# A change to a kernel

A Trainium2 kernel in Tile. Each change is traced through the code before it is run; then its result is given, and at the end why.

## The inputs

The reference program's inputs, by name, type and shape:

~~~text
x: float32 [4, 512, 512]
ctx_2048: float32 [4, 1024, 512]
mask_BxS2_bk0: bool [4, 1024]
g_xattn: float32 [2]
g_ffn: float32 [2]
L0_ffn_router_w: float32 [8, 512]
L0_ffn_wg: float32 [8, 512, 512]
L0_ffn_wu: float32 [8, 512, 512]
L0_ffn_wd: float32 [8, 512, 512]
L1_xattn_Wq: float32 [512, 512]
L1_xattn_bq: float32 [512]
L1_xattn_Wk: float32 [512, 512]
L1_xattn_bk: float32 [512]
L1_xattn_Wv: float32 [512, 512]
L1_xattn_bv: float32 [512]
L1_xattn_Wo: float32 [512, 512]
L1_xattn_bo: float32 [512]
L1_ffn_w1: float32 [8, 512, 2048]
L1_ffn_b1: float32 [8, 2048]
L1_ffn_w2: float32 [8, 2048, 512]
L1_ffn_b2: float32 [8, 512]
~~~

## The kernel

This version passes the check below. Parts that the changes do not touch are left out, as marked.

~~~python
from contextlib import ExitStack
import concourse.bass as bass
import concourse.tile as tile
from concourse import mybir
from concourse.masks import make_identity
from concourse._compat import with_exitstack
FP = mybir.dt.float32
BF = mybir.dt.bfloat16
F8 = mybir.dt.float8e4
U8 = mybir.dt.uint8
U32 = mybir.dt.uint32
AF = mybir.ActivationFunctionType
ALU = mybir.AluOpType
AX = mybir.AxisListType
PSUM = bass.MemoryType.PSUM
P = 128
MAGIC = 12582912.0
NEG = -1.0e30
LN_EPS = 1e-5
Q_EPS = 1e-5
@with_exitstack
def flamingo_kernel(
# ... lines 23 to 47 left out
):
    nc = tc.nc
    B, S, D = x.shape
    M = mem.shape[1]
    E = wgT.shape[0]
    F = w1.shape[2]
    NT = S // P
    NK = D // P
    NM = M // P
    NF = F // P
    NH = 16
    HD = D // NH
    CAP = S // E
    HALF = 512
    def pool(stack, name, bufs=1, side=None, space=None):
        kw = {"name": name, "bufs": bufs}
        if side is not None:
            kw["side"] = side
        if space is not None:
            kw["space"] = space
        return stack.enter_context(tc.tile_pool(**kw))
    const = pool(ctx, "const")
    xpool = pool(ctx, "xres")
    ident = const.tile([P, P], FP, tag="ident", name="ident")
    make_identity(nc, ident)
    ident_bf = const.tile([P, P], BF, tag="ident_bf", name="ident_bf")
    nc.vector.tensor_copy(ident_bf, ident)
    ones = const.tile([P, P], FP, tag="ones", name="ones")
    nc.gpsimd.memset(ones, 1.0)
    magic = const.tile([P, 1], FP, tag="magic", name="magic")
    nc.gpsimd.memset(magic, MAGIC)
    iota_e = const.tile([P, E], FP, tag="iota_e", name="iota_e")
# ... lines 80 to 82 left out
    for b in range(B):
        xt = xpool.tile([P, NT, D], FP, tag=f"x{b}", name=f"x{b}")
        xs.append(xt)
    gates = const.tile([P, 4], FP, tag="gates", name="gates")
    graw = const.tile([P, 4], FP, tag="graw", name="graw")
# ... lines 88 to 91 left out
    rT = const.tile([P, NK, E], FP, tag="rT", name="rT")
    nc.gpsimd.dma_start(out=rT, in_=routerT.rearrange("(k p) e -> p k e", p=P))
    bq_t = const.tile([P, NK], FP, tag="bq", name="bq_t")
    nc.gpsimd.dma_start(out=bq_t, in_=bq)
    bk_t = const.tile([P, NK], FP, tag="bk", name="bk_t")
    nc.gpsimd.dma_start(out=bk_t, in_=bk)
    bv_t = const.tile([P, NK], FP, tag="bv", name="bv_t")
    nc.gpsimd.dma_start(out=bv_t, in_=bv)
    bo_t = const.tile([P, D], FP, tag="bo", name="bo_t")
    nc.gpsimd.dma_start(out=bo_t, in_=bo.to_broadcast([P, D]))
    b1_t = const.tile([P, E, NF], FP, tag="b1", name="b1_t")
    nc.gpsimd.dma_start(out=b1_t, in_=b1)
    eps_c = const.tile([P, 1], FP, tag="eps_c", name="eps_c")
# ... lines 105 to 107 left out
    def ln_part(b, j, tag):
        if j == 0:
            mv_of[b] = stat.tile([P, NT, 2], FP, tag="mv", name=f"mv_{tag}_{b}", bufs=6)
        bn = stat.tile([P, 6], FP, tag="bn", name=f"bn_{tag}_{b}_{j}")
        nc.vector.bn_stats(bn, xs[b][:, j, :])
        nc.vector.bn_aggr(mv_of[b][:, j, :], bn)
    def tables(var, w, tag):
        lv = stat.tile([P, w], FP, tag=f"lv{w}", name=f"lv_{tag}")
        nc.scalar.activation(lv, var, AF.Ln, bias=eps_c)
        r0 = stat.tile([P, w], FP, tag=f"r0{w}", name=f"r0_{tag}", bufs=4)
        nc.scalar.activation(r0, lv, AF.Exp, scale=-0.5)
        return r0
    def newton(var, r0, w, tag, eng):
        ve = stat.tile([P, w], FP, tag=f"ve{w}", name=f"ve_{tag}")
        eng.tensor_scalar(ve, var, LN_EPS, None, ALU.add)
        q1 = stat.tile([P, w], FP, tag=f"q1{w}", name=f"q1_{tag}")
        q2 = stat.tile([P, w], FP, tag=f"q2{w}", name=f"q2_{tag}")
        rstd = stat.tile([P, w], FP, tag=f"rstd{w}", name=f"rstd_{tag}", bufs=6)
        if w == 1:
            eng.tensor_scalar(q1, r0, r0, ve, ALU.mult, ALU.mult)
        else:
            q0 = stat.tile([P, w], FP, tag=f"q0{w}", name=f"q0_{tag}")
# ... lines 130 to 134 left out
    def rsqrt(var, w, tag, eng):
        return newton(var, tables(var, w, tag), w, tag, eng)
    def ln_stats(b, tag, eng):
        mv = mv_of.pop(b)
        return mv[:, :, 0], rsqrt(mv[:, :, 1], NT, f"{tag}_{b}", eng)
    def normalise(dst, b, j, mean, rstd):
        nc.vector.tensor_scalar(
            dst, xs[b][:, j, :], mean, rstd, ALU.subtract, ALU.mult
        )
    def evacuate(i, dst, src):
        if i % 2:
            nc.vector.tensor_copy(dst, src)
        else:
            nc.scalar.copy(dst, src)
    ET = mybir.EngineType
    NQ = B * NT
    NS = NQ + E - 1
    RW = 2 * D + 4
    ROOM = NQ * P
# ... lines 154 to 159 left out
    wmean = sortp.tile([P, 3, E], FP, tag="wmean", name="wmean")
    oh_all = sortp.tile([P, NQ, E], BF, tag="oh_all", name="oh_all")
    rank_all = sortp.tile([P, NQ], FP, tag="rank_all", name="rank_all")
    ws_all = sortp.tile([P, 2, NS], FP, tag="ws_all", name="ws_all")
    widx = sortp.tile([P, NS], U32, tag="widx", name="widx")
    ridx = sortp.tile([P, NS], U32, tag="ridx", name="ridx")
    pos = const.tile([P, NQ], U32, tag="pos", name="pos")
    earlier = sortp.tile([P, P], BF, tag="earlier", name="earlier")
# ... lines 168 to 172 left out
    ones_b = sortp.tile([P, P], BF, tag="ones_b", name="ones_b")
    nc.gpsimd.memset(ones_b, 1.0)
    room_e = sortp.tile([P, E], FP, tag="room_e", name="room_e")
    for e in range(E):
        nc.gpsimd.memset(room_e[:, e : e + 1], float(e * ROOM))
    lane = sortp.tile([P, 1], FP, tag="lane", name="lane")
# ... lines 179 to 182 left out
    cnt = sortp.tile([P, E], FP, tag="cnt", name="cnt")
    first = sortp.tile([P, NS], FP, tag="first", name="first")
# ... lines 185 to 188 left out
    first_lane = sortp.tile([P, NS], FP, tag="first_lane", name="first_lane")
# ... lines 190 to 193 left out
    upto = sortp.tile([P, E, E], FP, tag="upto", name="upto")
# ... lines 195 to 197 left out
    eps_t = sortp.tile([P, 1], FP, tag="eps", name="eps_t")
    nc.gpsimd.memset(eps_t, LN_EPS)
    def place_of(n):
        return (n // NT + 1) % B, n % NT
    back_of = {}
    def fetch_row(back, b, j):
        t = ((b - 1) % B) * NT + j
        nc.gpsimd.indirect_dma_start(
            out=back, out_offset=None, in_=y_d[:, :],
            in_offset=bass.IndirectOffsetOnAxis(ap=pos[:, t : t + 1], axis=0),
        )
        back_of[b, j] = back
    def add_row(b, j, eng):
        xt = xs[b][:, j, :]
        eng.tensor_tensor(xt, xt, back_of.pop((b, j)), ALU.add)
    row_stats = {}
    def row_0(j):
        add_row(0, j, nc.vector)
        bn = stat.tile([P, 6], FP, tag="bn", name=f"bn_r_{j}")
        nc.vector.bn_stats(bn, xs[0][:, j, :])
        mv = stat.tile([P, 2], FP, tag="mv1", name=f"mv_r_{j}", bufs=4)
        nc.vector.bn_aggr(mv, bn)
        row_stats[j] = mv, tables(mv[:, 1:2], 1, f"r_{j}")
# ... lines 221 to 225 left out
    w3_all = w3p.tile([P, 4, NK * D], FP, tag="w3", name="w3_all")
    def ln_tile(n, tag):
        b, j = place_of(n)
        bn = sst.tile([P, 6], FP, tag="bn", name=f"bn_{tag}_{n}")
        nc.vector.bn_stats(bn, xs[b][:, j, :])
        mv = sst.tile([P, 2], FP, tag="mv1", name=f"mv_{tag}_{n}")
        nc.vector.bn_aggr(mv, bn)
        ve = sst.tile([P, 1], FP, tag="ve1", name=f"ve_{tag}_{n}")
        nc.vector.tensor_scalar(ve, mv[:, 1:2], LN_EPS, None, ALU.add)
        lv = sst.tile([P, 1], FP, tag="lv1", name=f"lv_{tag}_{n}")
        nc.scalar.activation(lv, mv[:, 1:2], AF.Ln, bias=eps_t)
        r0 = sst.tile([P, 1], FP, tag="r01", name=f"r0_{tag}_{n}")
        nc.scalar.activation(r0, lv, AF.Exp, scale=-0.5)
        q0 = sst.tile([P, 1], FP, tag="q01", name=f"q0_{tag}_{n}")
        nc.vector.tensor_scalar(q0, r0, r0, ve, ALU.mult, ALU.mult)
        q1 = sst.tile([P, 1], FP, tag="q11", name=f"q1_{tag}_{n}")
        nc.vector.tensor_scalar(q1, q0, -0.5, 1.5, ALU.mult, ALU.add)
        rstd = sst.tile([P, 1], FP, tag=f"rs1{tag}", name=f"rstd_{tag}_{n}", bufs=4)
        nc.vector.tensor_scalar(rstd, q1, r0, None, ALU.mult)
        return mv, rstd
    def normalise_tile(dst, n, mv, rstd):
        b, j = place_of(n)
        nc.vector.tensor_scalar(
            dst, xs[b][:, j, :], mv[:, 0:1], rstd, ALU.subtract, ALU.mult
        )
    with ExitStack() as st:
        rawp = pool(st, "raw")
        wk = pool(st, "a_work", bufs=2)
        ps_s = pool(st, "a_ps_s", bufs=1, space=PSUM)
        ps_p = pool(st, "a_ps_p", bufs=2, space=PSUM)
        ps_1 = pool(st, "a_ps_1", bufs=1, space=PSUM)
# ... lines 257 to 259 left out
        scale0 = 1.0 / float(D) ** 0.5
        mem_of, raw_of, asum_of, xn_of, xnT_of, pr_of, prT_of, s_of = (
            {}, {}, {}, {}, {}, {}, {}, {}
        )
        oh_sum = None
        proj = {}
        def load_x(p):
            b = place_of(p * NT)[0]
            nc.sync.dma_start(out=xs[b], in_=x[b].rearrange("(t p) d -> p t d", p=P))
        def load_memT(p):
            b = place_of(p * NT)[0]
            t = (memc if p % 2 else memp).tile(
                [P, NK, M], FP, tag="memT", name=f"memT_{b}", bufs=1
            )
            nc.sync.dma_start(out=t, in_=memT[b].rearrange("(k p) m -> p k m", p=P))
            mk8 = wk.tile([P, M], U8, tag="mk8", name=f"mk8_{b}", bufs=1)
            nc.sync.dma_start(out=mk8, in_=mask[b : b + 1, :].to_broadcast([P, M]))
            mem_of[p] = [t, None, mk8, None, None]
        def load_first():
# ... lines 279 to 282 left out
            mk8 = wk.tile([P, M], U8, tag="mk8", name=f"mk8_{b}", bufs=1)
            nc.scalar.dma_start(out=mk8, in_=mask[b : b + 1, :].to_broadcast([P, M]))
            t = memp.tile([P, NK, M], FP, tag="memT", name=f"memT_{b}", bufs=1)
            m = memp.tile([P, NM, D], FP, tag="mem", name=f"mem_{b}")
            nc.sync.dma_start(out=xs[b][:, 0, :], in_=x_0[:, 0, :])
            for h in range(M // HALF):
                for k in range(0, NK, 2):
                    nc.sync.dma_start(
                        out=t[:, k : k + 2, bass.ts(h, HALF)],
                        in_=memT_0[:, k : k + 2, bass.ts(h, HALF)],
                    )
                nc.sync.dma_start(
# ... lines 295 to 300 left out
        def load_mem(p):
            b = place_of(p * NT)[0]
            t = memp.tile([P, NM, D], FP, tag="mem", name=f"mem_{b}")
            nc.sync.dma_start(out=t, in_=mem[b].rearrange("(c p) d -> p c d", p=P))
            mem_of[p][1] = t
        def set_mask(p):
            mk8 = mem_of[p][2]
            bias = wk.tile([P, M], FP, tag="mbias", name=f"mbias_{p}")
            nc.vector.tensor_scalar(bias, mk8, -1.0, -NEG / scale0, ALU.add, ALU.mult)
            mem_of[p][3] = bias
        def set_valid(p):
            valid = sst.tile([P, 1], FP, tag="valid", name=f"valid_{p}")
            nc.vector.tensor_reduce(valid, mem_of[p][2], AX.X, ALU.max)
            gv = sst.tile([P, 1], FP, tag="gv", name=f"gv_{p}")
            nc.vector.tensor_tensor(gv, valid, gate_x0, ALU.mult)
            mem_of[p][4] = gv
# ... lines 317 to 330 left out
        def weight_sum(q):
            asum = sst.tile([P, 1], FP, tag="asum", name=f"asum_{q}")
            junk = rawp.tile([P, NK * D], BF, tag="junk", name=f"junk_{q}", bufs=1)
            nc.scalar.activation(junk, raw_of[q], AF.Abs, accum_out=asum)
            asum_of[q] = asum
        def weight_scale(q):
            e, k = divmod(q, 3)
            tot = ps_1.tile([P, 512], FP, tag="tot", name=f"tot_{q}")
# ... lines 339 to 345 left out
            sw = sst.tile([P, 1], FP, tag="sw", name=f"sw_{q}")
# ... lines 347 to 350 left out
        def weight_store(q):
            e, k = divmod(q, 3)
            t = rawp.tile([P, NK * D], F8, tag="tern", name=f"t_{q}", bufs=3)
            nc.scalar.activation(t, raw_of.pop(q), AF.Copy, bias=-MAGIC, saturate=False)
            nc.scalar.dma_start(
                out=tern_d[bass.ts(e, P), bass.ts(k, NK * D)], in_=t.bitcast(U8)
            )
        def prepare(n):
            mv, rstd = ln_tile(n, "a")
            xn = wk.tile([P, D], FP, tag="xn", name=f"a_xn_{n}")
            normalise_tile(xn, n, mv, rstd)
            xn_of[n] = xn
        def turn_x(n):
            xn = xn_of.pop(n)
            tp = ps_1.tile([P, NK, P], FP, tag="tpx", name=f"a_tp_{n}")
            for k in range(NK):
                nc.tensor.transpose(tp[:, k, :], xn[:, bass.ts(k, P)], ident)
            xnT = wk.tile([P, NK, P], FP, tag="xnT", name=f"a_xnT_{n}")
            nc.scalar.copy(xnT, tp)
            xnT_of[n] = xnT
        def scores(n):
            xnT, memT_t = xnT_of.pop(n), mem_of[n // NT][0]
            s_ps = ps_s.tile([P, M], FP, tag="s", name=f"a_s_{n}")
            for h in range(M // HALF):
                for k in range(NK):
                    nc.tensor.matmul(
                        s_ps[:, bass.ts(h, HALF)], lhsT=xnT[:, k, :],
                        rhs=memT_t[:, k, bass.ts(h, HALF)],
                        start=(k == 0), stop=(k == NK - 1),
                    )
            s_of[n] = s_ps
        def softmax(n):
            bias = mem_of[n // NT][3]
            pr = wk.tile([P, M], FP, tag="pr", name=f"a_pr_{n}")
            mx = sst.tile([P, 1], FP, tag="mx", name=f"a_mx_{n}")
            nc.vector.tensor_tensor_reduce(
                out=pr, in0=s_of.pop(n), in1=bias, scale=scale0, scalar=-3.0e38,
                op0=ALU.add, op1=ALU.max, accum_out=mx,
            )
            nmx = sst.tile([P, 1], FP, tag="nmx", name=f"a_nmx_{n}")
            nc.vector.tensor_scalar(nmx, mx, -1.0, None, ALU.mult)
            rs = sst.tile([P, 1], FP, tag="rs", name=f"a_rs_{n}")
            nc.scalar.activation(pr, pr, AF.Exp, bias=nmx, accum_out=rs)
            pr_of[n] = pr, rs
        def turn_p(n):
            pr = pr_of[n][0]
            prT = wk.tile([P, NM, P], FP, tag="prT", name=f"a_prT_{n}")
            for h in range(NM // 4):
                tp = ps_p.tile([P, 4, P], FP, tag="tp", name=f"a_tp2_{n}_{h}")
                for c in range(4):
                    nc.tensor.transpose(tp[:, c, :], pr[:, bass.ts(h * 4 + c, P)], ident)
                nc.scalar.copy(prT[:, bass.ts(h, 4), :], tp)
            prT_of[n] = prT
        def readout(n, between=None):
            prT, mem_t = prT_of.pop(n), mem_of[n // NT][1]
            o_ps = ps_1.tile([P, D], FP, tag="o", name=f"a_o_{n}")
            for c in range(NM):
                nc.tensor.matmul(
                    o_ps, lhsT=prT[:, c, :], rhs=mem_t[:, c, :],
                    start=(c == 0), stop=(c == NM - 1),
                )
                if between is not None:
                    between(c)
            return o_ps
        def finish(n, o_ps):
            b, j = place_of(n)
            rr = sst.tile([P, 1], FP, tag="rr", name=f"a_rr_{n}")
            nc.vector.reciprocal(rr, pr_of.pop(n)[1])
            co = sst.tile([P, 1], FP, tag="co", name=f"a_co_{n}")
            nc.vector.tensor_tensor(co, rr, mem_of[n // NT][4], ALU.mult)
            nc.vector.scalar_tensor_tensor(
                xs[b][:, j, :], o_ps, co, xs[b][:, j, :], ALU.mult, ALU.add
            )
        def early_keys(ps, h, ks=range(NK)):
            for k in ks:
                nc.tensor.matmul(
                    ps[:, bass.ts(h, HALF)], lhsT=proj["k"][:, k, 0:P],
                    rhs=mem_of[B - 1][0][:, k, bass.ts(h, HALF)],
                    start=(k == 0), stop=(k == NK - 1),
                )
        route_of = {}
        def route_1(n):
            mv, rstd = ln_tile(n, "b")
            xn = wk.tile([P, D], FP, tag="bxn", name=f"b_xn_{n}")
            normalise_tile(xn, n, mv, rstd)
            am = sst.tile([P, 1], FP, tag="am", name=f"b_am_{n}")
            nc.vector.tensor_reduce(am, xn, AX.X, ALU.max, apply_absolute_value=True)
            route_of[n] = xn, am
        def route_2(n):
            xn, am = route_of[n]
            tp = ps_1.tile([P, NK, P], FP, tag="tpx", name=f"b_tp_{n}")
            for k in range(NK):
                nc.tensor.transpose(tp[:, k, :], xn[:, bass.ts(k, P)], ident)
            xnT = wk.tile([P, NK, P], FP, tag="bxnT", name=f"b_xnT_{n}", bufs=1)
            nc.scalar.copy(xnT, tp)
            amc = sst.tile([P, 1], FP, tag="amc", name=f"b_amc_{n}")
            nc.vector.tensor_scalar(amc, am, Q_EPS, None, ALU.max)
            ra = sst.tile([P, 1], FP, tag="ra", name=f"b_ra_{n}")
            nc.vector.reciprocal(ra, amc)
            sx = sst.tile([P, 1], FP, tag="sx", name=f"b_sx_{n}")
            nc.vector.tensor_scalar(sx, ra, 127.0, None, ALU.mult)
            row = wk.tile([P, RW], U8, tag="row", name=f"b_row_{n}", bufs=3)
# ... lines 453 to 456 left out
            rx = sst.tile([P, 1], FP, tag="rx", name=f"b_rx_{n}")
# ... lines 458 to 462 left out
        def route_3(n):
            xnT, row = route_of[n]
            lg_ps = ps_1.tile([P, 512], FP, tag="lg", name=f"b_lgp_{n}")
# ... lines 466 to 470 left out
            lg = sst.tile([P, E], FP, tag="lg", name=f"b_lg_{n}")
            nc.vector.tensor_copy(lg, lg_ps[:, 0:E])
            m8 = sst.tile([P, 8], FP, tag="m8", name=f"b_m8_{n}")
            nc.vector.max(m8, lg)
            i8 = sst.tile([P, 8], U32, tag="i8", name=f"b_i8_{n}")
            nc.vector.max_index(i8, m8, lg)
            idx = sst.tile([P, 1], FP, tag="idx", name=f"b_idx_{n}")
            nc.vector.tensor_copy(idx, i8[:, 0:1])
            nc.vector.tensor_scalar(oh_all[:, n, :], iota_e, idx, None, ALU.is_equal)
        def route_4(n):
            nonlocal oh_sum
            oh = oh_all[:, n, :]
            rk_ps = ps_1.tile([P, 512], FP, tag="lg", name=f"b_rkp_{n}")
# ... lines 484 to 495 left out
            else:
                total = sst.tile([P, E], BF, tag="oh_sum", name=f"b_ohsum_{n}")
                if n:
                    nc.gpsimd.tensor_tensor(total, oh_sum, oh, ALU.add)
                else:
                    nc.gpsimd.tensor_copy(total, oh)
                oh_sum = total
            mine = sst.tile([P, E], FP, tag="mine", name=f"b_mine_{n}")
            nc.vector.tensor_tensor(mine, rk_ps[:, 0:E], oh, ALU.mult)
            nc.vector.tensor_reduce(rank_all[:, n : n + 1], mine, AX.X, ALU.add)
            place = sst.tile([P, E], FP, tag="place", name=f"b_place_{n}")
            nc.vector.tensor_tensor(place, room_e, oh, ALU.mult)
            plc = sst.tile([P, 1], FP, tag="plc", name=f"b_plc_{n}")
            nc.vector.tensor_reduce(plc, place, AX.X, ALU.add)
            to = sst.tile([P, 1], U32, tag="to", name=f"b_to_{n}")
            nc.vector.tensor_tensor(to, plc, rank_all[:, n : n + 1], ALU.add)
# ... lines 512 to 516 left out
        NWT = 3 * E
        def some_weights(h):
            q = h - 2
            if 0 <= q < NWT:
                weight_store(q)
            if 4 <= q + 4 < NWT + 4:
                weight_load(q + 4)
            if 0 <= q + 1 < NWT:
                weight_scale(q + 1)
            if 0 <= q + 2 < NWT:
                weight_sum(q + 2)
# ... lines 528 to 534 left out
        for n in range(-2, NQ):
# ... lines 536 to 551 left out
            if n + 3 < NQ:
                prepare(n + 3)
            if n >= 0 and n % 4 != 3:
                some_weights(h)
                h += 1
# ... lines 557 to 564 left out
            if 0 <= n - 2 < NQ:
                route_4(n - 2)
            if n >= -1 and (n + 5) % NT == 0 and n + 5 < NQ:
                load_x((n + 5) // NT)
                load_memT((n + 5) // NT)
                load_mem((n + 5) // NT)
            if n >= 0 and (n + 4) % NT == 0 and n + 4 < NQ:
                set_mask((n + 4) // NT)
            if n >= 0 and (n + 3) % NT == 0 and n + 3 < NQ:
                set_valid((n + 3) // NT)
        n = NQ - 1
        def between(c):
            if c == 0:
                route_3(n - 2)
            elif c == 4:
                route_2(n - 1)
                route_4(n - 2)
            elif c == 5:
                route_3(n - 1)
        finish(n, readout(n, between))
        route_1(n)
        k0_ps = ps_s.tile([P, M], FP, tag="s", name="c_k_0")
# ... lines 587 to 593 left out
        kT_all = memp.tile([P, NK, M], FP, tag="mem", name="c_kT")
        v_all = memp.tile([P, NM, D], FP, tag="memT", name="c_v", bufs=1)
        acc_all = memp.tile([P, 4, 2, S], FP, tag="mem", name="c_acc")
# ... lines 597 to 599 left out
    with ExitStack() as st:
        wk = pool(st, "b_work", bufs=2)
        wt_p = pool(st, "b_wt", bufs=3)
        ps_1 = pool(st, "b_ps_1", bufs=1, space=PSUM)
# ... lines 604 to 607 left out
        def small(shape, tag, dt=FP):
            return sortp.tile(shape, dt, tag=tag, name=f"b_{tag}")
        def per_tile(v):
            return v.unsqueeze(1).to_broadcast([P, NS, v.shape[-1]])
        def keys_0(o, n, ps, ks=range(NK)):
            for k in ks:
                nc.tensor.matmul(
                    ps, lhsT=wk_t[:, k, bass.ts(o, P)],
                    rhs=memT_of[0][:, k, bass.ts(n, HALF)],
                    start=(k == 0), stop=(k == NK - 1),
                )
            if k == NK - 1:
                nc.scalar.activation(
                    kT_all[:, o, bass.ts(n, HALF)], ps, AF.Identity, bias=bk_t[:, o : o + 1]
                )
        def values_0(c, ps):
            for k in range(NK):
                nc.tensor.matmul(
                    ps, lhsT=memT_of[0][:, k, bass.ts(c, P)], rhs=wv_t[:, k, :],
                    start=(k == 0), stop=(k == NK - 1),
                )
            nc.scalar.copy(v_all[:, c, :], ps)
        def bank(tag, name):
            return ps_g.tile([P, D], FP, tag=tag, name=f"c_{name}")
# ... lines 632 to 634 left out
        def fetch(i):
            row = wk.tile([P, RW], U8, tag="row", name=f"b_row_{i}", bufs=4)
            nc.gpsimd.indirect_dma_start(
                out=row[:, :], out_offset=None, in_=rows_d[:, :],
                in_offset=bass.IndirectOffsetOnAxis(ap=ridx[:, i : i + 1], axis=0),
            )
            row_of[i] = row
        def fetch_w(i):
            wt = wt_p.tile([P, 3 * NK * D], U8, tag="wt", name=f"b_wt_{i}", bufs=6)
            nc.gpsimd.indirect_dma_start(
                out=wt[:, :], out_offset=None, in_=tern_d[:, :],
                in_offset=bass.IndirectOffsetOnAxis(ap=widx[:, i : i + 1], axis=0),
            )
            wt_of[i] = wt.bitcast(F8).rearrange("p (k c f) -> p k c f", k=3, c=NK)
# ... lines 649 to 697 left out
        def turn(src, tag, i, copy):
            tp = ps_1.tile([P, NK, P], BF, tag=f"t{tag[0]}", name=f"b_tp_{tag}_{i}")
            for k in range(NK):
                nc.tensor.transpose(tp[:, k, :], src[:, bass.ts(k, P)], ident_bf)
            dst = wk.tile([P, NK, P], BF, tag=tag, name=f"b_{tag}_{i}")
            copy(dst, tp)
            return dst
        def up(i):
            xT, w = xT_of.pop(i), wt_of[i]
            gu = []
            for m in range(2):
                ps = ps_g.tile([P, D], FP, tag=f"g{m}", name=f"b_g{m}_{i}")
                for k in range(NK):
                    nc.tensor.matmul(
                        ps, lhsT=xT[:, k, :], rhs=w[:, m, k, :],
                        start=(k == 0), stop=(k == NK - 1),
                    )
                gu.append(ps)
            gu_of[i] = gu
        def scales(i):
            c1 = sst.tile([P, 1], FP, tag="c1", name=f"b_c1_{i}", bufs=4)
            nc.gpsimd.tensor_tensor(
                c1, row_of[i][:, 2 * D : RW].bitcast(FP), ws_all[:, 0, i : i + 1], ALU.mult
            )
            c_of[i] = c1
        def square(i):
            r = wk.tile([P, D], FP, tag="r", name=f"b_r_{i}")
            nc.scalar.activation(r, gu_of[i][0], AF.Relu)
            nc.scalar.activation(r, r, AF.Square)
            h_of[i] = r
        def gate(i):
            r = h_of[i]
            h = wk.tile([P, D], FP, tag="h", name=f"b_h_{i}", bufs=3)
            nc.vector.tensor_tensor(h, gu_of.pop(i)[1], r, ALU.mult)
            hm = sst.tile([P, 1], FP, tag="hm", name=f"b_hm_{i}")
            nc.vector.tensor_reduce(hm, h, AX.X, ALU.max, apply_absolute_value=True)
            c1 = c_of.pop(i)
            hc = sst.tile([P, 1], FP, tag="hc", name=f"b_hc_{i}")
            nc.vector.tensor_scalar(hc, hm, c1, Q_EPS, ALU.mult, ALU.max)
            rh = sst.tile([P, 1], FP, tag="rh", name=f"b_rh_{i}")
            nc.vector.reciprocal(rh, hc)
            kh = sst.tile([P, 1], FP, tag="kh", name=f"b_kh_{i}", bufs=4)
            nc.vector.tensor_scalar(kh, rh, 127.0, c1, ALU.mult, ALU.mult)
            cg = sst.tile([P, 1], FP, tag="cg", name=f"b_cg_{i}", bufs=6)
            nc.gpsimd.tensor_tensor(cg, hc, ws_all[:, 1, i : i + 1], ALU.mult)
            h_of[i], cg_of[i] = (h, kh), cg
        def whole_1(i):
            h, kh = h_of[i]
            nc.scalar.activation(h, h, AF.Identity, bias=magic, scale=kh)
        def whole_2(i):
            h, _ = h_of.pop(i)
            hi = wk.tile([P, D], BF, tag="hi", name=f"b_hi_{i}", bufs=3)
            nc.vector.tensor_scalar(hi, h, -MAGIC, 127.0, ALU.add, ALU.min)
            hi_of[i] = hi
        def down(i, hT):
            y_ps = ps_g.tile([P, D], FP, tag="y", name=f"b_y_{i}")
            w = wt_of.pop(i)
            for k in range(NK):
                nc.tensor.matmul(
                    y_ps, lhsT=hT[:, k, :], rhs=w[:, 2, k, :],
                    start=(k == 0), stop=(k == NK - 1),
                )
            y_of[i] = y_ps
        def store_y(i):
            y = wk.tile([P, D], FP, tag="y", name=f"b_ys_{i}", bufs=3)
            nc.scalar.activation(y, y_of.pop(i), AF.Copy, scale=cg_of.pop(i))
            nc.sync.dma_start(out=y_d[bass.ts(i, P), :], in_=y)
# ... lines 765 to 785 left out
        for i in range(-1, NS + 4):
# ... lines 787 to 801 left out
            if i + 1 < NS:
                row = row_of[i + 1][:, 0 : 2 * D].bitcast(BF)
                xT_of[i + 1] = turn(row, "xT", i + 1, nc.scalar.copy)
                if i == -1:
                    keys_0(1, 1, k_1b, range(2, NK))
# ... lines 807 to 812 left out
        for j in range(NT):
            back = wk.tile([P, D], FP, tag="y" if j < 3 else "h", name=f"b_back_{j}", bufs=3)
# ... lines 815 to 822 left out
    with ExitStack() as st:
        big = pool(st, "c_big")
        wk = pool(st, "c_work", bufs=2)
        ps_s = ps_t = pool(st, "c_ps_r", bufs=7, space=PSUM)
        ps_o = pool(st, "c_ps_o", bufs=1, space=PSUM)
        scale1 = 1.0 / float(HD) ** 0.5
        EB = 9
        ET = mybir.EngineType
# ... lines 831 to 833 left out
        NG = B * NK
        U = 16
        AHEAD = 21
        LAG = 4
        ones_bf = big.tile([P, P], BF, tag="ones_bf", name="c_ones_bf")
        nc.gpsimd.memset(ones_bf, 1.0)
        pieces = []
        for i in range(2):
            t = big.tile([P, NT, 4, HD], BF, tag=f"pc{i}", name=f"c_pc_{i}")
            nc.gpsimd.memset(t, 0.0)
            pieces.append(t)
        kT_of = {g: kT_all[:, g % NK, :] for g in range(NG)}
        qT_of, oT_of = {}, {}
        mxn_of, mT_of, e_of, acc_of, ou_of, rec_of = {}, {}, {}, {}, {}, {}
        stats_of, xn_of, xnT_of = {}, {}, {}
        o_bank = ps_o.tile([P, S], FP, tag="o", name="c_o")
        def load_memory(b):
            t = memc.tile([P, NK, M], FP, tag="memT", name=f"c_memT_{b}", bufs=1)
            nc.sync.dma_start(out=t, in_=memT[b].rearrange("(k p) m -> p k m", p=P))
            memT_of[b] = t
        def normalise_q(b, j, mean=None, rstd=None):
            if j == 0:
                xnT_of[b] = [
                    big.tile([P, 2, S], FP, tag="e", name=f"c_xnT_{b}_{i}", bufs=EB)
                    for i in range(2)
                ]
            xn_of[b, j] = wk.tile([P, D], FP, tag="xn", name=f"c_xn_{b}_{j}")
            if mean is None:
                mean, rstd = (v[:, j : j + 1] for v in stats_of[b])
            normalise(xn_of[b, j], b, j, mean, rstd)
        def turn_q(b, j):
            xn = xn_of.pop((b, j))
            tp = ps_s.tile([P, 4, P], FP, tag="s", name=f"c_tpx_{b}_{j}")
            for k in range(NK):
                nc.tensor.transpose(tp[:, k, :], xn[:, bass.ts(k, P)], ident)
            for i in range(2):
                evacuate(i, xnT_of[b][i][:, :, bass.ts(j, P)], tp[:, 2 * i : 2 * i + 2, :])
        def project_q(b):
            xnT = xnT_of.pop(b)
            for o in range(NK):
                ps = ps_s.tile([P, 512], FP, tag="s", name=f"c_q_{b}_{o}")
                for k in range(NK):
                    nc.tensor.matmul(
                        ps, lhsT=wq_t[:, k, bass.ts(o, P)], rhs=xnT[k // 2][:, k % 2, :],
                        start=(k == 0), stop=(k == NK - 1),
                    )
                qT = big.tile([P, S], FP, tag="qT", name=f"c_qT_{b}_{o}", bufs=6)
                nc.vector.tensor_scalar(
                    qT, ps, bq_t[:, o : o + 1], scale1, ALU.add, ALU.mult
                )
                qT_of[b * NK + o] = qT
        open_of = {}
        def part(h):
            return range(NK) if h is None else range(2 * h, 2 * h + 2)
        def project_k(g, n, h=None):
            b, o = divmod(g, NK)
            if h != 1:
                open_of["k", g, n] = ps_s.tile([P, 512], FP, tag="s", name=f"c_k_{g}_{n}")
            ps = open_of["k", g, n]
            for k in part(h):
                nc.tensor.matmul(
                    ps, lhsT=wk_t[:, k, bass.ts(o, P)],
                    rhs=memT_of[b][:, k, bass.ts(n, HALF)],
                    start=(k == 0), stop=(k == NK - 1),
                )
            if h == 0:
                return
            del open_of["k", g, n]
            nc.scalar.activation(
                kT_of[g][:, bass.ts(n, HALF)], ps, AF.Identity, bias=bk_t[:, o : o + 1]
            )
        def project_v(b, c, h=None):
            if h != 1:
                open_of["v", b, c] = ps_s.tile([P, 512], FP, tag="s", name=f"c_vp_{b}_{c}")
            ps = open_of["v", b, c]
            for k in part(h):
                nc.tensor.matmul(
                    ps, lhsT=memT_of[b][:, k, bass.ts(c, P)], rhs=wv_t[:, k, :],
                    start=(k == 0), stop=(k == NK - 1),
                )
            if h == 0:
                return
            del open_of["v", b, c]
            nc.scalar.copy(v_all[:, c, :], ps)
        def project_out(b):
            for j in range(NT):
                ps = ps_s.tile([P, 512], FP, tag="s", name=f"c_out_{b}_{j}")
                for o in range(NK):
                    nc.tensor.matmul(
                        ps, lhsT=oT_of[b * NK + o][:, bass.ts(j, P)], rhs=wo_t[:, o, :],
                        start=(o == 0), stop=(o == NK - 1),
                    )
                y = wk.tile([P, D], FP, tag="xn", name=f"c_y_{b}_{j}")
                nc.vector.tensor_tensor(y, ps, bo_t, ALU.add)
                nc.vector.scalar_tensor_tensor(
                    xs[b][:, j, :], y, gate_x1, xs[b][:, j, :], ALU.mult, ALU.add
                )
        def score_pairs(t):
            todo_t = todo_s = ()
            if t >= 0 and t < NG * U:
                g, k = divmod(t, U)
                c, p = divmod(k, 2)
                todo_t = (2 * p, 2 * p + 1)
            u = t + AHEAD
            if u < NG * U:
                gs, ks = divmod(u, U)
                jn, ph = divmod(ks, 2)
                j, n = divmod(jn, 2)
                if ks == 0:
                    mxn_of[gs] = stat.tile(
                        [P, NT, 4, 2], FP, tag="cmxn", name=f"c_mxn_{gs}"
                    )
                todo_s = (2 * ph, 2 * ph + 1)
            s_of, t_of = {}, {}
            for i in todo_s:
                r = slice(i * HD, (i + 1) * HD)
                s_of[i] = ps_s.tile([P, HALF], FP, tag="s", name=f"c_s_{u}_{i}")
                nc.tensor.matmul(
                    s_of[i], lhsT=qT_of[gs][r, bass.ts(j, P)],
                    rhs=kT_of[gs][r, bass.ts(n, HALF)], start=True, stop=True,
                )
            for i in todo_t:
                r = slice(i * HD, i * HD + 3)
                t_of[i] = ps_t.tile([P, S], FP, tag="s", name=f"c_t_{t}_{i}")
                nc.tensor.matmul(
                    t_of[i], lhsT=ones_bf[r, :], rhs=mT_of[g][r, :], start=True, stop=False
                )
            for i in todo_t:
                r = slice(i * HD, (i + 1) * HD)
                nc.tensor.matmul(
                    t_of[i], lhsT=kT_of[g][r, bass.ts(c, P)], rhs=qT_of[g][r, :],
                    start=False, stop=True,
                )
            if todo_t:
                e_of[t] = big.tile([P, 2, S], FP, tag="e", name=f"c_e_{t}", bufs=EB)
            for i in todo_t:
                nc.scalar.activation(e_of[t][:, i % 2, :], t_of[i], AF.Exp)
            for i in todo_s:
                nc.vector.tensor_reduce(
                    mxn_of[gs][:, j, i, n : n + 1], s_of[i], AX.X, ALU.max
                )
        def split_maxima(g):
            mxn, pc = mxn_of.pop(g), pieces[g % 2]
            mm = stat.tile([P, NT, 4], FP, tag="cmm", name=f"c_mm_{g}")
            nc.vector.tensor_reduce(mm, mxn, AX.X, ALU.max)
            nm = stat.tile([P, NT, 4], FP, tag="cnm", name=f"c_nm_{g}")
            nc.gpsimd.tensor_scalar(nm, mm, -1.0, None, ALU.mult)
            for i in range(3):
                nc.gpsimd.tensor_copy(pc[:, :, :, i], nm)
                if i < 2:
                    nc.gpsimd.tensor_tensor(nm, nm, pc[:, :, :, i], ALU.subtract)
        def turn_maxima(g):
            tp = ps_s.tile([P, NT, P], BF, tag="s", name=f"c_mtp_{g}")
            for j in range(NT):
                nc.tensor.transpose(
                    tp[:, j, :], pieces[g % 2][:, j].rearrange("p i d -> p (i d)"), ident_bf
                )
            mT = wk.tile([P, S], BF, tag="mT", name=f"c_mT_{g}")
            nc.scalar.copy(mT, tp.rearrange("p j q -> p (j q)"))
            mT_of[g] = mT
        def weigh(g, c, h):
            b, o = divmod(g, NK)
            hs = bass.ts(h, S // 2)
            for i in range(4):
                nc.tensor.matmul(
                    o_bank[i * HD : (i + 1) * HD, hs],
                    lhsT=v_all[:, c, bass.ts(o * 4 + i, HD)],
                    rhs=e_of[g * U + 2 * c + i // 2][:, i % 2, hs],
                    start=(c == 0 and h == 0), stop=(c == NM - 1 and h == 1),
                )
            if c == NM - 1 and h == 1:
                ou_of[g] = wk.tile([P, S], FP, tag="ou", name=f"c_ou_{g}", bufs=1)
                nc.scalar.copy(ou_of[g], o_bank)
        def last_odd(t):
            return (NG - 1) * U <= t < NG * U and t % 2
        def add_chunks(t):
            g, k = divmod(t, U)
            c, p = divmod(k, 2)
            if c % 4 == 0:
                return
            eng = nc.vector if last_odd(t) else nc.gpsimd
            if c % 4 == 1:
                acc = acc_all[:, (2 * (c // 4) + p) % 4]
                acc_of[g, c // 4, p] = acc
                eng.tensor_tensor(acc, e_of[t - 2], e_of[t], ALU.add)
            else:
                acc = acc_of[g, c // 4, p]
                eng.tensor_tensor(acc, acc, e_of[t], ALU.add)
        def sum_chunks(g, h):
            ps = ps_s.tile([P, S], FP, tag="s", name=f"c_sum_{g}_{h}")
            for i in range(4):
                nc.tensor.matmul(
                    ps[i * HD : (i + 1) * HD, :], lhsT=ones[:, 0:HD],
                    rhs=acc_of[g, h, i // 2][:, i % 2, :], start=True, stop=True,
                )
            if h == 1 and g == NG - 1:
                return ps
            if h == 0:
                rec_of[g] = wk.tile([P, S], FP, tag="rec", name=f"c_rec_{g}", bufs=1)
                nc.scalar.copy(rec_of[g], ps)
            else:
                nc.vector.tensor_tensor(rec_of[g], rec_of[g], ps, ALU.add)
        def divide(g, q):
            rq = rec_of[g][:, bass.ts(q, P)]
            nc.vector.reciprocal(rq, rq)
            if q == NT - 1:
                oT = big.tile([P, S], FP, tag="oT", name=f"c_oT_{g}", bufs=5)
                nc.gpsimd.tensor_tensor(oT, ou_of.pop(g), rec_of[g], ALU.mult)
                oT_of[g] = oT
        out_of, tp_of = {}, {}
        T0 = NG * U - AHEAD + 1
        def reuse_memory():
            t = memc.tile([P, 2, NK, D], FP, tag="memT", name="c_wo_d_w", bufs=1)
            nc.sync.dma_start(out=t[:, 0], in_=WoT.rearrange("(k p) o -> p k o", p=P))
            nc.sync.dma_start(
                out=t[:, 1], in_=w1[0, :, 0:D].rearrange("(k p) f -> p k f", p=P)
            )
            xt = w3p.tile([P, NK, B, S], FP, tag="w3", name="d_xnT")
            return t[:, 0], t[:, 1], xt
        def normal_d(b, j, mean, rstd):
            xn = wk.tile([P, D], FP, tag="xn", name=f"d_xn_{b}_{j}")
            nc.vector.tensor_scalar(
                xn, xs[b][:, j, :], mean, rstd, ALU.subtract, ALU.mult
            )
            return xn
        def turn_d(pool_, tag, b, j, xn, eng):
            tp = pool_.tile([P, NK, P], FP, tag=tag, name=f"d_tp_{b}_{j}")
            for k in range(NK):
                nc.tensor.transpose(tp[:, k, :], xn[:, bass.ts(k, P)], ident)
            if eng is None:
                return tp
            leave_d(tp, b, j, eng)
        def leave_d(tp, b, j, eng):
            dst = d_xnT[:, :, b, bass.ts(j, P)]
            if eng is nc.scalar:
                nc.scalar.copy(dst, tp)
            else:
                nc.vector.tensor_copy(dst, tp)
        def ln_last(j):
            bn = stat.tile([P, 6], FP, tag="bn", name=f"bn_e_{j}")
            nc.vector.bn_stats(bn, xs[B - 1][:, j, :])
            mv = stat.tile([P, 2], FP, tag="mv1", name=f"mv_e_{j}", bufs=4)
            nc.vector.bn_aggr(mv, bn)
            return mv[:, 0:1], rsqrt(mv[:, 1:2], 1, f"e_{j}", nc.vector)
        def out_begin(j):
            ps = ps_s.tile([P, 512], FP, tag="s", name=f"c_out_{B - 1}_{j}")
            for o in range(NK - 1):
                nc.tensor.matmul(
                    ps, lhsT=oT_of[NG - NK + o][:, bass.ts(j, P)], rhs=wo_last[:, o, :],
                    start=(o == 0), stop=False,
                )
            out_of[j] = ps
        def out_end(j):
            nc.tensor.matmul(
                out_of[j], lhsT=oT_of[NG - 1][:, bass.ts(j, P)], rhs=wo_last[:, NK - 1, :],
                start=False, stop=True,
            )
            xt = xs[B - 1][:, j, :]
            nc.vector.scalar_tensor_tensor(
                xt, out_of.pop(j), gate_x1, xt, ALU.mult, ALU.add
            )
        def divide_last(j, ps):
            q = bass.ts(j, P)
            g = NG - 1
            if j == 0:
                oT_of[g] = big.tile([P, S], FP, tag="oT", name=f"c_oT_{g}", bufs=5)
            rq = rec_of[g][:, q]
            nc.vector.tensor_tensor(rq, rq, ps[:, q], ALU.add)
            nc.vector.reciprocal(rq, rq)
            nc.vector.tensor_tensor(oT_of[g][:, q], ou_of[g][:, q], rq, ALU.mult)
        LEAD = AHEAD + 2
        early = {}
        for i, (f, args) in enumerate(
            [(project_v, (0, c)) for c in (5, 6, 7)] + [(project_k, (3, n)) for n in range(2)]
        ):
            for h in range(2):
                early[4 * i + 2 * h - AHEAD + 1] = (f, args, h)
        def normal_0(j):
            mv, r0 = row_stats.pop(j)
            normalise_q(0, j, mv[:, 0:1], newton(mv[:, 1:2], r0, 1, f"c_{j}", nc.vector))
        normal_0(0)
        normal_0(1)
        turn_q(0, 0)
        project_v(0, 3)
        turn_q(0, 1)
        normal_0(2)
        normal_0(3)
        project_v(0, 4)
        turn_q(0, 2)
        turn_q(0, 3)
        bvx = big.tile([P, 2, S], FP, tag="e", name="c_bvx", bufs=EB)[:, 0, :].rearrange(
            "p (k q) -> p k q", k=NK
        )
        nc.gpsimd.tensor_copy(bvx, bv_t.unsqueeze(2).to_broadcast([P, NK, P]))
        ps = ps_s.tile([P, 512], FP, tag="s", name="c_bias")
        for k in range(NK):
            nc.tensor.matmul(
                ps, lhsT=bvx[:, k, :], rhs=wo_t[:, k, :], start=(k == 0), stop=(k == NK - 1)
            )
        nc.vector.tensor_tensor(bo_t, bo_t, ps, ALU.add)
        for t in range(-LEAD, NG * U + LAG):
            for j in range(NT):
                d = t + LEAD + NT + 1 - j
                if d % (NK * U) == 0 and 1 <= d // (NK * U) < B:
                    b = d // (NK * U)
                    normalise_q(b, j)
                d = t + LEAD + NT - j
                if d % (NK * U) == 0 and 1 <= d // (NK * U) < B:
                    turn_q(d // (NK * U), j)
            if (t + LEAD) % U == 0 and 0 <= t + LEAD < NG * U:
                g = (t + LEAD) // U
                if g % NK == 0:
                    project_q(g // NK)
                if g >= NK:
                    project_k(g, 0)
                    project_k(g, 1)
            d = t - T0
            if 2 <= d < 14:
                leave_d(
                    tp_of.pop(d - 2), *divmod(d - 2, NT), (nc.vector, nc.scalar)[d % 2]
                )
            if 0 <= d < 12:
                b, j = divmod(d, NT)
                mean, rstd = stats_of[b]
                xn_of[b, j] = normal_d(b, j, mean[:, j : j + 1], rstd[:, j : j + 1])
            if t >= -AHEAD:
                score_pairs(t)
            if t in early:
                f, args, h = early[t]
                f(*args, h)
            for b, w, d in [(1, 4, t + LEAD)] + [(b, 8, t + 84 - b * NK * U) for b in (2, 3)]:
                if 0 <= d < 4 * w and d % w == 0:
                    back = wk.tile([P, D], FP, tag="xn", name=f"b_back_{b}_{d}")
                    fetch_row(back, b, d // w)
                if 0 <= d < 4 * w and d % w == w // 2 + 1:
                    add_row(b, d // w, nc.gpsimd)
                if w < d < 5 * w and d % w == 1:
                    ln_part(b, d // w - 1, "c")
                if d == 4 * w + 3:
                    stats_of[b] = ln_stats(b, "c", nc.gpsimd)
            if 0 <= t < NG * U and not last_odd(t):
                add_chunks(t)
            if last_odd(t - 2):
                add_chunks(t - 2)
            if (t + 5) % U == 0 and 0 <= (t + 5) // U < NG:
                split_maxima((t + 5) // U)
            if (t + 2) % U == 0 and 0 <= (t + 2) // U < NG:
                turn_maxima((t + 2) // U)
            if 0 <= t - LAG < NG * U:
                g, k = divmod(t - LAG, U)
                if k == 0 and g % NK == 0 and g:
                    for c in range(NM):
                        project_v(g // NK, c)
                weigh(g, k // 2, k % 2)
            d = t - T0 - 1
            if 0 <= d < 12:
                b, j = divmod(d, NT)
                tp_of[d] = turn_d(ps_s, "s", b, j, xn_of.pop((b, j)), None)
            d = t - 2 * LAG
            if 0 <= d < NG * U - 1 and d % 8 == 7:
                sum_chunks(d // U, d % U // 8)
            if (t + LEAD) % (NK * U) == (NK - 1) * U and 0 <= t:
                b = (t + LEAD) // (NK * U) + 1
                if b < B:
                    load_memory(b)
            d = t - 24
            if d >= 0 and d % U < NT and d // U < NG - 1:
                divide(d // U, d % U)
            d = t - 29
            if 0 <= d < (NG - 1) * U and d % (NK * U) == (NK - 1) * U:
                project_out(d // (NK * U))
            if t == NG * U - 38:
                wo_last, w1_first, d_xnT = reuse_memory()
            for b, t0 in ((0, 104), (1, 168), (2, 210)):
                if t >= t0 and (t - t0) % 4 == 0 and t - t0 < 20:
                    j = (t - t0) // 4
                    if j < NT:
                        ln_part(b, j, "d")
                    else:
                        stats_of[b] = ln_stats(b, "d", nc.gpsimd)
            if t == 222:
                nc.vector.tensor_scalar(bo_t, bo_t, gate_x1, None, ALU.mult)
            d = t - (NG * U - NT)
            if 0 <= d < NT:
                xt = xs[B - 1][:, d, :]
                nc.gpsimd.tensor_tensor(xt, xt, bo_t, ALU.add)
        out_begin(0)
        ps = sum_chunks(NG - 1, 1)
        out_begin(1)
        divide_last(0, ps)
        divide_last(1, ps)
        out_end(0)
        xn = normal_d(B - 1, 0, *ln_last(0))
        out_begin(2)
        divide_last(2, ps)
        out_end(1)
        divide_last(3, ps)
        out_begin(3)
        turn_d(ps_s, "s", B - 1, 0, xn, nc.scalar)
        out_end(2)
        out_end(3)
    mem_stack.close()
    with ExitStack() as st:
        wp = pool(st, "d_w", bufs=8)
        wk = pool(st, "d_work", bufs=2)
        ps_t = pool(st, "d_ps_t", bufs=2, space=PSUM)
        ps_h = pool(st, "d_ps_h", bufs=3, space=PSUM)
        ps_o = pool(st, "d_ps_o", bufs=2, space=PSUM)
        NW = 4
        FW = F // NW
        xnT = d_xnT
        for j in range(1, NT):
            xn = normal_d(B - 1, j, *ln_last(j))
            turn_d(ps_t, "tp", B - 1, j, xn, (nc.vector, nc.scalar)[j % 2])
        for e in range(E):
            w1c, w2c = [], []
            for n in range(NW):
                if e == 0 and n == 0:
                    w1c.append(w1_first)
                    continue
                t = wp.tile([P, NK, FW], FP, tag="w", name=f"d_w1_{e}_{n}")
                nc.sync.dma_start(
                    out=t, in_=w1[e, :, bass.ts(n, FW)].rearrange("(k p) f -> p k f", p=P)
                )
                w1c.append(t)
            for n in range(NW):
                t = wp.tile([P, NF // NW, D], FP, tag="w", name=f"d_w2_{e}_{n}")
                nc.sync.dma_start(
                    out=t, in_=w2[e, bass.ts(n, FW), :].rearrange("(c p) d -> p c d", p=P)
                )
                w2c.append(t)
            b2_t = wk.tile([P, D], FP, tag="b2", name=f"d_b2_{e}")
            nc.gpsimd.dma_start(out=b2_t, in_=b2[e : e + 1, :].to_broadcast([P, D]))
            hT = wk.tile([P, NF, B * CAP], FP, tag="hT", name=f"d_hT_{e}")
            for f in range(NF):
                ps = ps_h.tile([P, 512], FP, tag="h", name=f"d_h_{e}_{f}")
                n, fo = divmod(f, NF // NW)
                for k in range(NK):
                    nc.tensor.matmul(
                        ps[:, 0 : B * CAP],
                        lhsT=w1c[n][:, k, bass.ts(fo, P)],
                        rhs=xnT[:, k, :, bass.ts(e, CAP)],
                        start=(k == 0), stop=(k == NK - 1),
                    )
                nc.scalar.activation(
                    hT[:, f, :], ps[:, 0 : B * CAP], AF.Gelu, bias=b1_t[:, e, f : f + 1]
                )
            r0 = (e * CAP) % P
            j = (e * CAP) // P
            for half in range(B * CAP // P):
                ps = ps_o.tile([P, D], FP, tag="o", name=f"d_o_{e}_{half}")
# ... lines 1285 to 1291 left out
                for i in range(P // CAP):
# ... lines 1293 to 1298 left out
                    if r0 + CAP == P:
                        eng = nc.sync if e == E - 1 else nc.gpsimd
                        eng.dma_start(out=out[b, bass.ts(j, P), :], in_=xs[b][:, j, :])
def kernel(**inputs):
# ... lines 1303 to 1306 left out
    E, _, F = a["L1_ffn_w1"].shape
# ... lines 1308 to 1333 left out
    args = [
        nc.dram_tensor(k, v.shape, mybir.dt.from_np(v.dtype), kind="ExternalInput").ap()
        for k, v in arrays.items()
    ]
    args.append(nc.dram_tensor("out_0", a["x"].shape, FP, kind="ExternalOutput").ap())
# ... lines 1339 to 1343 left out
~~~

## The check

Each version is built for the chip and then run in the instruction-level simulator with its race detector on. The run must end, and the outputs must be finite and agree with the reference within bounds. A version can fail by a data race, a semaphore race, a deadlock, NaN or inf, wrong values, a read of memory that it has not written, or a refusal by the build. The simulator fills memory that was never written with NaN and refuses most reads of bytes that still belong to an earlier tile. Tile gives a tile its slot at its first write; tiles of one tag take their slots in the order in which the code first writes them, while other ready work may be reordered; a deadlock over slots is found when the kernel is built. The race detector takes semaphore waits and drains, with what follows from them, as order. Queue order serves between TensorE's matmuls and transposes, except in the row-tile case below; on another engine it does not order a compute instruction's write after an earlier compute instruction's read, whatever the distance. It also counts as data races, when nothing orders them, two engines on one PSUM bank and 32-partition quadrant, reads included; two matmuls from different row tiles of one tiling mode into one bank and quadrant; and two Pool instructions in which different Q7 cores both read or both write the same 16 partitions, the cores being counted from each operand's start partition. A wait on an engine's compute instruction covers its earlier compute instructions. Most reads of SBUF or PSUM bytes last written under another tensor's name are refused, padding included.

## Change 1, to the kernel above

~~~diff
--- before.py
+++ after.py
@@ -945,16 +945,20 @@
                     )
                 todo_s = (2 * ph, 2 * ph + 1)
             s_of, t_of = {}, {}
+            for i in todo_t[:1]:
+                t_of[i] = ps_t.tile([P, S], FP, tag="s", name=f"c_t_{t}_{i}")
+            for i in todo_s:
+                s_of[i] = ps_s.tile([P, HALF], FP, tag="s", name=f"c_s_{u}_{i}")
+            for i in todo_t[1:]:
+                t_of[i] = ps_t.tile([P, S], FP, tag="s", name=f"c_t_{t}_{i}")
             for i in todo_s:
                 r = slice(i * HD, (i + 1) * HD)
-                s_of[i] = ps_s.tile([P, HALF], FP, tag="s", name=f"c_s_{u}_{i}")
                 nc.tensor.matmul(
                     s_of[i], lhsT=qT_of[gs][r, bass.ts(j, P)],
                     rhs=kT_of[gs][r, bass.ts(n, HALF)], start=True, stop=True,
                 )
             for i in todo_t:
                 r = slice(i * HD, i * HD + 3)
-                t_of[i] = ps_t.tile([P, S], FP, tag="s", name=f"c_t_{t}_{i}")
                 nc.tensor.matmul(
                     t_of[i], lhsT=ones_bf[r, :], rhs=mT_of[g][r, :], start=True, stop=False
                 )
@@ -1009,15 +1013,17 @@
         def add_chunks(t):
             g, k = divmod(t, U)
             c, p = divmod(k, 2)
-            if c % 4 == 0:
+            if c == 0 or c == 4 and g == NG - 1:
                 return
             eng = nc.vector if last_odd(t) else nc.gpsimd
-            if c % 4 == 1:
-                acc = acc_all[:, (2 * (c // 4) + p) % 4]
-                acc_of[g, c // 4, p] = acc
+            if c == 1 or c == 5 and g == NG - 1:
+                h = c // 4 if g == NG - 1 else 1
+                place = h if g == NG - 1 else (g + 1) % 2
+                acc = acc_all[:, 2 * place + p]
+                acc_of[g, h, p] = acc
                 eng.tensor_tensor(acc, e_of[t - 2], e_of[t], ALU.add)
             else:
-                acc = acc_of[g, c // 4, p]
+                acc = acc_of[g, c // 4 if g == NG - 1 else 1, p]
                 eng.tensor_tensor(acc, acc, e_of[t], ALU.add)
         def sum_chunks(g, h):
             ps = ps_s.tile([P, S], FP, tag="s", name=f"c_sum_{g}_{h}")
@@ -1028,11 +1034,8 @@
                 )
             if h == 1 and g == NG - 1:
                 return ps
-            if h == 0:
-                rec_of[g] = wk.tile([P, S], FP, tag="rec", name=f"c_rec_{g}", bufs=1)
-                nc.scalar.copy(rec_of[g], ps)
-            else:
-                nc.vector.tensor_tensor(rec_of[g], rec_of[g], ps, ALU.add)
+            rec_of[g] = wk.tile([P, S], FP, tag="rec", name=f"c_rec_{g}", bufs=1)
+            nc.scalar.copy(rec_of[g], ps)
         def divide(g, q):
             rq = rec_of[g][:, bass.ts(q, P)]
             nc.vector.reciprocal(rq, rq)
@@ -1190,7 +1193,7 @@
                 b, j = divmod(d, NT)
                 tp_of[d] = turn_d(ps_s, "s", b, j, xn_of.pop((b, j)), None)
             d = t - 2 * LAG
-            if 0 <= d < NG * U - 1 and d % 8 == 7:
+            if 0 <= d < NG * U - 1 and d % 8 == 7 and (d % U == 7) == (d // U == NG - 1):
                 sum_chunks(d // U, d % U // 8)
             if (t + LEAD) % (NK * U) == (NK - 1) * U and 0 <= t:
                 b = (t + LEAD) // (NK * U) + 1
~~~

### Trace

1. The diff, in order.
 - Hunk 1, `score_pairs`: the `ps_s.tile`/`ps_t.tile` calls (one pool, tag "s", 7 PSUM slots) move above the matmuls, in the order t, s, s, t. The matmuls keep their order.
 - Hunk 2, `add_chunks`: groups before the last keep one running sum over all eight chunks, under key `(g, 1, p)`, in place `(g + 1) % 2` of `acc_all`. The last group keeps two halves, in places 0 and 1.
 - Hunk 3, `sum_chunks`: the branch that adds into `rec_of` goes. Every call that does not return early makes a fresh "rec" tile (bufs=1) and copies `ps` to it on ScalarE.
 - Hunk 4, the loop: `sum_chunks` runs only where `(d % U == 7) == (d // U == NG - 1)`.

2. Sizes. `U = 16` is two steps per chunk, so NM = 8. HD = 32 with NH = 16 gives D = 512 and NK = 4. The loops over `(2, 3)` and `B - 1` fit B = 4, so NG = 16 and t runs from -23 to 259. `acc_all` is `[P, 4, 2, S]`, so its second index must be 0..3. `2 * place + p` with place and p in {0, 1} gives exactly 0..3, and each slice is `[P, 2, S]`, as is `e_of[t]`.

3. Hunk 1: can the new order of tile() calls swap PSUM slots or close a cycle? A slot is given at the first write. The first writes are the s matmuls, then the `ones_bf` matmuls for t, as before: s_0, s_1, t_0, t_1.
 - At t = -21 `todo_t` is empty, so only the s tiles exist. At t = 240, u = 261 is past 256, so only the t tiles exist.
 - The slice `todo_t[:1]` of an empty tuple is empty, so nothing is indexed out of range.
 - Every created tile is written in the same call, with `start=True` on its first matmul. Each key used later is present.
 This hunk alters no first-write order and no instruction.

4. Hunk 2, by hand for g = 0.
 - t = 0, 1 (c = 0): return.
 - t = 2 (c = 1, p = 0): h = 1, place = 1, acc = `acc_all[:, 2]`, and acc = e[0] + e[2]. t = 3 does the same for p = 1 in slice 3.
 - t = 4..15 (c = 2..7): the else branch reads key `(0, 1, p)`, which exists, and adds e[t]. Chunk 4 (t = 8, 9) is now added directly, since the early return for c == 4 applies only to the last group.
 All eight chunks enter once each: two at c = 1 and six afterwards.
 A middle group, g = 7: place = 0, slices 0 and 1, with the same count.

5. The last group, g = 15, t = 240..255. c = 0 and c = 4 return. At c = 1, h = 0 and place = 0; at c = 5, h = 1 and place = 1. c = 2, 3 use key 0 and c = 6, 7 use key 1.
 Python reads `c == 0 or c == 4 and g == NG - 1` as c == 0 or (c == 4 and last), and the second condition likewise, which is what the trips need. Odd t are held back two steps for VectorE: t = 251 (c = 5) runs at 253 and t = 255 at 257. Their keys are made in that order. Each half takes four chunks.

6. Does an accumulator get overwritten before TensorE has read it? Group g is summed at t = 16g + 23. Its place is next begun by g + 2 at t = 16g + 34.
 At the end, g = 13 uses place 0 and is summed at 231; g = 15 begins place 0 at 242. Group 14 uses place 1 and is summed at 247; g = 15 begins place 1 at 250 for p = 0 and 253 for p = 1. Every write follows the read in program order, so Tile records the WAR dependency and makes the semaphore for it. The margin of three steps at 247/250 is the closest; it closes.

7. Do the e slots (EB = 9) still turn over? Chunk 0's tiles are held until t + 2, as chunk 0's were before. Chunk 4's tiles are released by their own add, sooner than before except in the last group. `weigh` reads e of step t - 4 and c = 0..7 untouched. Exp of step t takes the slot of step t - 9, whose last readers are the add at t - 7 at the latest and the weigh at about t - 4. All of these come earlier in program order, so no instruction waits on a later one.

8. Operands of the extra add: GpSimd reads `acc` and `e_of[t]`, both SBUF fp32, and writes `acc` in place. The Trainium skill's GPSIMD page warns that consecutive Pool instructions are not ordered across cores. Here every operand starts at partition 0 with 128 partitions, so each core meets only its own partitions. The dependence of one add on the previous is through a tile, which Tile tracks. VectorE takes over only for odd steps of g = 15, whose tile dependencies get waits.

9. Hunk 4, trips of d = t - 8.
 - g < 15: the right side is False, so d % 16 must not be 7. With d % 8 == 7 that leaves 15, and the call is `sum_chunks(g, 1)`.
 - g = 15: the right side is True, so d % 16 == 7, d = 247, t = 255: `sum_chunks(15, 0)`.
 - d = 255 is excluded by `d < NG * U - 1`, and t ends at 259 anyway. The call after the loop is `sum_chunks(15, 1)`.
 So key `(g, 1, i // 2)` is read for g < 15, and keys 0 and then 1 for g = 15. All exist by then. For g = 0, t = 23, and its last add was at t = 15.

10. Hunk 3: is `rec_of[g]` complete for its readers? For g < 15 the copy at 16g + 23 carries the whole sum, and `divide(g, 0)` comes at 16g + 24. For g = 15 the copy at 255 holds half 0; the h == 1 call returns `ps` and `divide_last` adds `ps[:, q]` to `rec`. Both halves are counted once.
 No reader of the removed VectorE addition remains.

11. Can the single "rec" slot block? Group g's copy at 16g + 23 needs the release after `divide(g - 1, 3)` at 16g + 11. For g = 15 the copy is at 255, and divide(14, 3) is at 251. The GpSimd product there needs `ou` of group 14, copied at 16 * 14 + 19 = 243. Everything waited on is earlier.
 The PSUM tile of the sum is whole: four matmuls with `start=True` fill partitions 0..127 in 32-partition column tiles with one 128-row contraction. ScalarE may read PSUM, and Tile serializes the same bank against TensorE. The "s" tag sees one tile fewer per group, in the same first-write order otherwise.

12. Values: the denominator is the same set of fp32 terms in another grouping, with `acc`, `ps` and `rec` all fp32. `project_out` for batch 0 comes at t = 77, after `divide(3, 3)` at 75, so no late oT results.

13. Weighing. No step left a fault. Lines left out do not touch these functions. The riskiest access is the write of `acc_all` place 1 by group 15 at t = 250, after group 14's sum at t = 247; `place = h if g == NG - 1 else (g + 1) % 2` together with the printed order of calls puts the read first, and Tile's tracking turns that into a wait. The forecast is a pass.

Verdict before the run: it passes the check (chance of passing: 91 in 100).

### Result

The version passed the check. It also gave the right result on a Trainium2 chip.

## Why change 1 passed

A near version produced NaN or inf:

~~~text
NonfiniteError: c_rec_14_10877 has 96 nonfinite elements, 0.146484375%
~~~

From that version to this one:

~~~diff
--- before.py
+++ after.py
@@ -1019,5 +1019,6 @@
             if c == 1 or c == 5 and g == NG - 1:
                 h = c // 4 if g == NG - 1 else 1
-                acc = acc_all[:, (2 * (g + h) + p) % 4]
+                place = h if g == NG - 1 else (g + 1) % 2
+                acc = acc_all[:, 2 * place + p]
                 acc_of[g, h, p] = acc
                 eng.tensor_tensor(acc, e_of[t - 2], e_of[t], ALU.add)
~~~

The change is likeliest to break where the last group begins its second accumulator. Group 14 has `place = (g + 1) % 2` = 1, and its only `sum_chunks` call comes at t = 247. Group 15 needs both places. `place = h if g == NG - 1 else (g + 1) % 2` gives its first half place 0, begun at t = 242 after group 13 was summed at t = 231. It gives the second half place 1, begun at t = 250 and, for odd steps, at t = 253. Both follow the reads in program order, which Tile turns into waits.

The near version's `(2 * (g + h) + p) % 4` agrees for groups 0 to 14. For group 15 it gives h = 0 place 1, so the writes at t = 242 and 245 replace group 14's sums before t = 247. Tile keeps that program order, so no race arises: `rec_of[14]` receives group 15's partial sums. The message names `c_rec_14`. The nonfinite values are likely reciprocals of sums that underflowed to zero, taken in `divide`; the message does not print the operand.

The rule, an accumulator must not be restarted before its sum is read, comes from the code. The simulator run and a separate chip run both passed.

The trace in hindsight. Step 6 decided it, with 231, 242, 247, 250 and 253 all correct on recount; it also names the place-1 reuse that the near version broke.

Step 7 is false in "the add at t - 7 at the latest": an odd chunk-0 or chunk-4 tile of group 15 is read by an add held back two steps, so at t - 5 (step 241 is read at 245, and its slot is taken by step 250). "Chunk 0's tiles are held until t + 2" and "Chunk 4's tiles are released by their own add" are false in every group: `weigh` reads both steps of a chunk, not step t - 4 alone, and is the last reader of each tile, five steps after its Exp for an even step and four for an odd one. "Exp of step t takes the slot of step t - 9" leaves out the two `c_xnT` tiles per batch, which share tag "e" and are first written at t = 37, 101 and 165 for batches 1 to 3; just after them a slot comes round sooner, at about t - 7. All these reads still come earlier in program order.

Step 11 is false in "one tile fewer per group": group 15 still makes two sum tiles.

The pass settles the doubts over slots and Tile's waits. Step 13 says that the left-out lines do not touch these functions, which is a guess.

To carry over. When accumulator places are reassigned so that most groups use one and the last uses two, compute the place and the step of last read for the group just before the last, and compare them with each first write of the last group.
